# A change to a kernel

A Trainium2 kernel in raw Bass. Each change is traced through the code before it is run; then its result is given, and at the end why.

## The inputs

The reference program's inputs, by name, type and shape:

~~~text
x: float32 [100000, 16]
src: int32 [50000]
dst: int32 [50000]
edge_attr_2: float32 [50000, 2]
edge_attr_8: float32 [50000, 8]
edge_weight: float32 [50000]
node_vec1: float32 [100000, 1]
L0_gnn_weight: float32 [16]
L0_gnn_self_loop_weight: float32 []
L1_gnn_weight: float32 [4, 4, 16, 16]
L2_gnn_ln_g_n: float32 [16]
L2_gnn_ln_b_n: float32 [16]
L2_gnn_We_n: float32 [8, 128]
L2_gnn_be_n: float32 [128]
L2_gnn_Wr_n: float32 [16, 8]
L2_gnn_b_n: float32 [8]
L2_gnn_ln_g_r: float32 [16]
L2_gnn_ln_b_r: float32 [16]
L2_gnn_We_r: float32 [8, 128]
L2_gnn_be_r: float32 [128]
L2_gnn_Wr_r: float32 [16, 8]
L2_gnn_b_r: float32 [8]
L3_gnn_W_msg_tp: float32 [16, 8, 16]
L3_gnn_W_msg_lin: float32 [16, 16]
L3_gnn_W_upd_tp: float32 [16, 16, 16]
L3_gnn_W_upd_lin: float32 [16, 16]
~~~

## The kernel

This version passes the check below. Parts that the changes do not touch are left out, as marked.

~~~python
import concourse.bass as bass
from concourse import mybir
from contextlib import ExitStack
P = 128
N, E, D = 100000, 50000, 16
COLS = 784
NPAD = P * COLS
BC = 14
NB = COLS // BC
BW = BC * D
CH = 112
NCH = COLS // CH
CW = CH * D
PER = CH // BC
FULL = N // COLS
LAST = N - FULL * COLS
WIDE = FULL // 16 * 16
ET = E // P
REST = E - ET * P
EC = 392
VS, GS = 14, 28
NAT = ET + 1
T = 448
G = 8
GROUPS = T // G
RING = 4
ROUNDS = GROUPS // RING
FD, FS = 21, 13
D_EW, D_SRC, D_LO, D_HI, D_REV, D_FWD = 0, 1, 2, 3, 4, 12
S_FWD, S_UV, S_DST, S_LO, S_HI = 0, 8, 10, 11, 12
T2 = 8
A9 = T2 + 1
HALF = 8
ZW = 448
EPS = 1e-5
class Steps:
    def __init__(self, eng, sem):
        self.eng, self.sem, self.base, self.turn, self.per, self.k = eng, sem, 0, 0, 0, 0
    def begin(self, turn, per):
        self.turn, self.per, self.k = turn, per, 0
    def end(self, turns):
        assert self.k == self.per, (self.k, self.per)
        self.base += self.per * turns
        self.begin(0, 0)
    def close(self):
        self.base += self.k
        self.begin(0, 0)
    def did(self, instruction):
        self.k += 1
        instruction.then_inc(self.sem, 1)
    def settle(self):
        self.eng.wait_ge(self.sem, self.turn * self.per + (self.base + self.k))
def build_gnn(nc, x_in, src_in, dst_in, attr2_in, attr8_in, attr8_rev_in, ew_in, w0_in, slw_in, w1_in,
# ... lines 54 to 57 left out
    ALU, ACT, AX = mybir.AluOpType, mybir.ActivationFunctionType, mybir.AxisListType
    NORM_MSG = float((D * T2) ** -0.5)
    NORM_UPD = float((D * D) ** -0.5)
    NORM_LIN = float(D ** -0.5)
    ctx = ExitStack()
    with ctx:
        def sb(name, shape, dt=f32):
            return ctx.enter_context(nc.sbuf_tensor(name, shape, dt))
        def sem(name):
            return ctx.enter_context(nc.semaphore(name))
        table = nc.dram_tensor("table", (NPAD, D), f32)
        rec_by = [nc.dram_tensor("edges_by_dst", (P * T, FD), f32),
                  nc.dram_tensor("edges_by_src", (P * T, FS), f32)]
        scan = [nc.dram_tensor(f"scan{s}", (P, T * BW), f32) for s in range(2)]
        x = sb("x", [P, COLS * D])
        h = sb("h", [P, COLS * D])
        natD = sb("natD", [P, NAT * FD])
        natS = sb("natS", [P, NAT * FS])
        work = sb("work", [P, 9216])
        ident = sb("ident", [P, P])
# ... lines 78 to 85 left out
        keep = [sb(f"keep{s}", [P, T]) for s in range(2)]
# ... lines 87 to 105 left out
        at = 0
        def stage(words, dt=f32):
            nonlocal at
            at += words
            ap = x[:, at - words:at]
            return ap.bitcast(dt) if dt != f32 else ap
# ... lines 112 to 115 left out
        OH = h[:, 0:NB * EC // 2].bitcast(bf16).rearrange("p (j u) -> p j u", j=NB)
        JG = NB * GS
# ... lines 118 to 130 left out
        at_lo = [work[:, i * 1024:(i + 1) * 1024] for i in range(2)]
        spread = [work[:, 2048 + i * G * BW:2048 + (i + 1) * G * BW] for i in range(2)]
# ... lines 133 to 136 left out
        def late(words):
            nonlocal nat_at
            nat_at += words
            return natD[:, nat_at - words:nat_at]
# ... lines 141 to 144 left out
        Wfin = late(P)
# ... lines 146 to 148 left out
        prod = late(2048)
        rootT = late(4 * P)
        rootH = late(2 * P)
        W4 = W1
        uA, tA = prod[:, 0:CW], prod[:, 0:CW]
        assert nat_at <= NAT * FD, nat_at
        sq2 = natS[:, 0:CW]
        small2 = natS[:, 4096:4096 + 4 * CH]
        wide = [natS[:, i * 1024:(i + 1) * 1024] for i in range(4)]
        rt = work[:, 0:2 * CW]
        tC, tD = work[:, 2 * CW:3 * CW], work[:, 3 * CW:4 * CW]
        halves = [work[:, 4 * CW + i * 512:4 * CW + (i + 1) * 512] for i in range(4)]
        psK = ctx.enter_context(nc.psum_tensor("psK", [P, 2048], f32))
        psX = ctx.enter_context(nc.psum_tensor("psX", [P, 2048], f32))
        psT = psX[:, 0:512]
# ... lines 164 to 167 left out
        psQ = [psX[:, 0:1024], psX[:, 1024:2048]]
# ... lines 169 to 204 left out
        run_out = [sem(f"out{p}") for p in range(2)]
# ... lines 206 to 208 left out
                 ("floor", "center2", "square2", "varsum2"), ("scaled", "mixed", "varsum"),
                 ("scaled", "mixed", "relu", "floor", "center2", "square2", "varsum2")]
        nd = [{n: sem(f"n{l}_{n}") for n in nnames if n not in lacks[l]} for l in range(4)]
        unames = ("loadA", "filled", "emptied", "prod", "used", "half", "preact", "silu", "resid", "done")
        up = {n: sem(f"u_{n}") for n in unames}
        root_s = {n: sem(f"r_{n}") for n in ("rows", "rowsS", "sums", "added")}
        def v3(ap, f=D):
            return ap.rearrange("p (u f) -> p u f", f=f)
        def node_rows(t):
            return t.ap().rearrange("(p c) f -> p (c f)", p=P)
        def slots(s):
            return rec_by[s].ap().rearrange("(p t) f -> p (t f)", p=P)
        def at_chunk(t, c):
            return t[:, c * CW:(c + 1) * CW]
        FIELDS = [FD, FS]
        ORDER = [0, 1, 0, 1]
        LO, HI, ROW = [D_LO, S_LO], [D_HI, S_HI], [D_SRC, S_DST]
        def field(l, k, f, n=1):
            F = FIELDS[ORDER[l]]
            return v3(rec[k][:, 0:G * F], F)[:, :, f:f + n]
        GATHERED = 16 * G
        PAST_GATHERED = [l * ROUNDS * GATHERED for l in range(4)]
        PAST_REC = [l * ROUNDS * 16 for l in range(4)]
        PAST_OUT = [l * (GROUPS // 2) * 16 for l in range(4)]
        MASKS = 12
        CLEARED = 12
        IDS = 16 * 4
        ATTRS = 16 * 8
        SMALL = 16 * 2
        WEIGHTS = 16 * (2 + 8 * 13)
        LATE = 16 * 9
        NATIVE = 16 * NAT
        BLOCKS = [(0, 2), (2, 2), (4, 2), (6, 1)]
        QUADS = CH // 4
        DEEP = 4
        LAG = DEEP - 1
        PARTS = [(0, 4), (4, 3), (7, 4), (11, 3)]
        def bank_T(c, j):
            return 4 * c + j if c < 2 else 16 + 12 * (c - 2) + j
        def bank_S(c, j):
            return 8 + 12 * c + j if c < NCH - 1 else 4 + 12 * c + j
        def bank_U(c, j):
            return bank_S(c, j) + 4
        def products(q):
            return (wide[q % DEEP].rearrange("p (u k i) -> p u k i", k=D, i=D),
                    halves[q % DEEP].rearrange("p (u k i) -> p u k i", k=D, i=D // 2))
        block = ctx.enter_context(nc.Block())
        @block.sync
        def _(sp):
            def load(o, i, signal):
                sp.dma_start(o, i).then_inc(signal, 16)
            sp.wait_ge(cleared, CLEARED)
            with nc.allow_non_contiguous_dma(reason="the last column of edges and small weights"):
                for t, a in zip(ids, (dst_in, src_in)):
# ... lines 263 to 269 left out
                def empty(s):
                    sp.dma_start(slots(s).rearrange("p (k w) -> p k w", w=ZW),
                                 zeros[:, None, :].to_broadcast([P, FIELDS[s] * T // ZW, ZW]))\
                        .then_inc(zeroed[s], 16)
                empty(0)
                load(w0[:, :], w0_in[None, :].to_broadcast([P, D]), small_in)
                load(slw1[:, :], slw_in[None, :].to_broadcast([P, 1]), small_in)
                sp.wait_ge(unstaged, 1)
                sp.wait_ge(copied, 6)
                for a, b in ((0, WIDE), (WIDE, FULL)):
                    load(x[a:b, :], x_in[a * COLS:b * COLS, :].rearrange("(p c) f -> p (c f)", c=COLS), x_in_sem)
# ... lines 281 to 299 left out
                for l in range(4):
                    s, e = ORDER[l], ed[l]
                    F = FIELDS[s]
                    def fetch(k, g):
                        sp.dma_start(rec[k][:, 0:G * F], slots(s)[:, bass.ds(g * (G * F), G * F)])\
                            .then_inc(rec_in[k], 16)
                    def keep_run(k, g):
                        sp.wait_ge(e["run"], G * g + G)
                        sp.dma_start(scan[l % 2].ap()[:, bass.ds(g * (G * BW), G * BW)], acc[k % 2])\
                            .then_inc(run_out[k % 2], 16)
                    if l < 2:
                        sp.wait_ge(placed[l], NATIVE)
                    for k in range(RING):
                        fetch(k, k)
# ... lines 314 to 317 left out
                    def refill(k, g):
                        sp.wait_ge(e["spread"], g + 1)
                        sp.wait_ge(e["lo"], g + 1)
                        fetch(k, g + RING)
                    refill(0, 0)
# ... lines 323 to 331 left out
                    for p in range(2):
                        sp.wait_ge(run_out[p], PAST_OUT[l] + 16 * (GROUPS // 2))
                    for c in range(NCH):
                        if l < 3:
                            if c >= 2:
                                sp.wait_ge(nd[l + 1]["took" if l else "mixed"], c - 1)
                            to, signal = tin[c % 2], nd[l + 1][f"load{c % 2}"]
                        else:
                            if c >= 1:
                                sp.wait_ge(up["filled"], bank_T(c - 1, 3) + 1)
                            to, signal = tA, up["loadA"]
                        for j in range(0, PER):
                            t = sp.value_load(last[s][0:1, bass.ds(j + c * PER, 1)], min_val=0, max_val=T - 1)
                            sp.dma_start(to[:, bass.ds(j * BW, BW)], scan[l % 2].ap()[:, bass.ds(t * BW, BW)])\
                                .then_inc(signal, 16)
        @block.gpsimd
        def _(pool):
            pool.memset(ident[:, :], 0.0).then_inc(masks, 1)
            pool.memset(lower[:, :], 1.0).then_inc(masks, 1)
            pool.memset(rowmask[:, :], 1.0).then_inc(masks, 1)
            pool.memset(padmask[:, :], 1.0).then_inc(masks, 1)
            pool.memset(allones[:, :], 1.0).then_inc(masks, 1)
            pool.iota(iota1[:, :], pattern=[[1, P]], base=1, channel_multiplier=0,
                      allow_small_or_imprecise_dtypes=True).then_inc(masks, 1)
            pool.iota(iotaT, pattern=[[1, T]], base=0, channel_multiplier=0,
                      allow_small_or_imprecise_dtypes=True).then_inc(masks, 1)
            pool.wait_ge(masks, 4)
            pool.affine_select(out=ident[:, :], in_=ident[:, :], compare_op=ALU.not_equal, fill=1.0, base=0,
# ... lines 360 to 369 left out
            def place(s):
                F, nat = FIELDS[s], (natD, natS)[s]
                pool.wait_ge(zeroed[s], 16)
                pool.wait_ge(copied, 6)
                for v in range(VS):
                    pool.wait_ge(places[s], v + 1)
                    for u in range(v * GS, min(v * GS + GS, NAT)):
                        n = REST if u == ET else P
                        pool.indirect_dma_start(
                            out=rec_by[s].ap(), out_offset=bass.IndirectOffsetOnAxis(ap=pos[s][0:n, u:u + 1], axis=0),
                            in_=nat[0:n, u * F:(u + 1) * F], in_offset=None).then_inc(placed[s], 16)
# ... lines 381 to 385 left out
                def gather(k, i, first=False):
                    pool.wait_ge(rec_in[k], i * 16 + (PAST_REC[l] + 16))
                    if not first:
                        pool.wait_ge(used, i * RING + (k - RING + 1))
                    for u in range(G):
                        pool.indirect_dma_start(
                            out=rows[k][:, u * D:(u + 1) * D], out_offset=None, in_=table.ap(),
                            in_offset=bass.IndirectOffsetOnAxis(
                                ap=rec[k][:, u * F + f:u * F + f + 1].bitcast(i32), axis=0))\
                            .then_inc(gath[k], 16)
# ... lines 396 to 403 left out
            def finish(c):
                xs = x[:, bass.ds(c * CW, CW)]
                pool.wait_ge(up["emptied"], bank_U(c, 3) + 1)
                pool.wait_ge(up["resid"], c + 1)
                nc.gpsimd.tensor_tensor(xs, xs, tC, ALU.add).then_inc(up["done"], 1)
            def update(c, first):
                xs = x[:, bass.ds(c * CW, CW)]
                for q in range(QUADS):
                    if q == 17 and not first:
                        finish(c - 1)
                    if q == 21:
                        nc.gpsimd.tensor_tensor(xs, xs, h[:, bass.ds(c * CW, CW)], ALU.add).then_inc(up["resid"], 1)
                    w, hf = products(q)
                    pool.wait_ge(up["used"], c * QUADS + (q + 1))
                    nc.gpsimd.tensor_tensor(hf, w[:, :, :, 0:8], w[:, :, :, 8:16], ALU.add).then_inc(up["half"], 1)
# ... lines 419 to 422 left out
        def _(pe):
            pe.wait_ge(masks, MASKS)
            def count(s):
# ... lines 426 to 428 left out
                for w, ps in ((allones, psX), (lower, psK)):
# ... lines 430 to 434 left out
                    k.then_inc(counted, 1)
                pe.wait_ge(places[s], VS)
                nc.tensor.transpose(psK[:, 0:P], first128, ident[:, :]).then_inc(firstT, 1)
                pe.wait_ge(hits, s + 1)
                nc.tensor.matmul(psK[:, 512:512 + T], onesf, hitT, start=True, stop=True).then_inc(firstT, 1)
            count(0)
            count(1)
            pe.wait_ge(kept, 2)
            def spin(n):
                for _ in range(n):
                    nc.tensor.matmul(psT[:, 256:512], ident[:, :], keep[0][:, 0:256], start=True, stop=True)
            for l in range(4):
                e = ed[l]
                if l == 1:
                    pe.wait_ge(expanded, 1)
                if l == 1:
                    parts = [(0, 32 * m, 32, W1[:, m * 512:(m + 1) * 512]) for m in range(4)]
# ... lines 452 to 458 left out
                def sums_of(q, tiles):
                    par = q % 2
                    for t in tiles:
                        o = t // 2 * 512 + t % 2 * BW
                        nc.tensor.matmul(psK[:, o:o + BW], at_lo[par][:, t * P:(t + 1) * P],
                                         spread[par][:, t * BW:(t + 1) * BW], start=True, stop=True)\
                            .then_inc(e["summed"], 1)
                def sums(i, k, half, first=False):
                    q = i * RING + (k - 1)
                    if half == 0:
                        pe.wait_ge(e["spread"], q + 1)
                        pe.wait_ge(e["lo"], q + 1)
                    if not first:
                        pe.wait_ge(e["run"], q * G + (4 * half + 4 - G))
                    sums_of(q, range(4 * half, 4 * half + 4))
                def late_product(g, m):
                    s, row, high, w = parts[m]
                    if g == 1:
                        pe.wait_ge(e["used"], m + 1)
                    elif g > 1:
                        pe.wait_ge(e["run"], (g - 2) * G + 2 * (m - 1))
                    nc.tensor.matmul(psK[:, (m - 2) * 512:(m - 2) * 512 + w.shape[1]],
                                     featT[row:row + high, s * P:(s + 1) * P], w[row:row + high, :],
                                     start=True, stop=True).then_inc(e["prod"], 1)
                def upper_sums(g):
                    pe.wait_ge(e["spread"], g)
                    pe.wait_ge(e["lo"], g)
                    if g > 1:
                        pe.wait_ge(e["run"], (g - 1) * G)
                    sums_of(g - 1, range(4, 8))
                def lower_sums(g):
                    for b in range(2):
                        pe.wait_ge(e["used"], g * n + 3 + b)
                        sums_of(g - 1, (2 * b, 2 * b + 1))
                def product(i, k, m, first):
                    g = i * RING + k
                    s, row, high, w = parts[m]
                    if not first:
                        pe.wait_ge(e["used"], (g - 1) * n + (m + 1))
                    nc.tensor.matmul(psP[m % 2][:, 0:w.shape[1]], featT[row:row + high, s * P:(s + 1) * P],
                                     w[row:row + high, :],
                                     start=True, stop=True).then_inc(e["prod"], 1)
                def root_rows(i, k):
                    pe.wait_ge(root_s["rows"], i * RING + (k + 1))
                    for b in range(BLOCKS[k][1]):
                        nc.tensor.transpose(psT[:, 256 + b * P:256 + (b + 1) * P], rootH[:, b * P:(b + 1) * P],
                                            ident[:, :])
                def root_products(i, k, first):
                    g = i * RING + k
                    pe.wait_ge(root_s["rowsS"], g + 1)
                    if not first:
                        pe.wait_ge(root_s["added"], g)
                    for b in range(BLOCKS[k][1]):
                        for s in range(2):
                            kk = nc.tensor.matmul(psR[:, b * P:(b + 1) * P],
                                                  rootT[:, (2 * s + b) * P:(2 * s + b + 1) * P],
                                                  Wroot[s], start=s == 0, stop=s == 1)
                    kk.then_inc(root_s["sums"], 1)
# ... lines 517 to 550 left out
                if l == 1:
                    pe.wait_ge(late_in, LATE)
                    nc.tensor.matmul(psR[:, 0:256], mlinT[0:D, :], upd[0:D, :], start=True, stop=True)\
                        .then_inc(w4_psum, 1)
                    pe.wait_ge(w4_ready, 1)
            def next_bank(n):
                if n >= 4:
                    pe.wait_ge(up["emptied"], n - 3)
                return (n % 4) * 512
            def sum_rows(c, j):
                pe.wait_ge(up["loadA"], c * (16 * PER) + 16 * PER)
                o = next_bank(bank_T(c, j))
                b0, nb = PARTS[j]
                for b in range(nb):
                    k = nc.tensor.transpose(psK[:, o + b * P:o + (b + 1) * P], tA[:, (b0 + b) * P:(b0 + b + 1) * P],
                                            ident[:, :])
                k.then_inc(up["filled"], 1)
            def silu_rows(c, j):
                pe.wait_ge(up["silu"], 2 * c + (1 + j // 2))
                o = next_bank(bank_S(c, j))
                b0, nb = PARTS[j]
                for b in range(nb):
                    k = nc.tensor.transpose(psK[:, o + b * P:o + (b + 1) * P], tC[:, (b0 + b) * P:(b0 + b + 1) * P],
                                            ident[:, :])
                k.then_inc(up["filled"], 1)
            def step_update(c, j):
                o = next_bank(bank_U(c, j))
                b0, nb = PARTS[j]
                for b in range(nb):
                    k = nc.tensor.matmul(psK[:, o + b * P:o + (b + 1) * P],
                                         rt[:, CW + (b0 + b) * P:CW + (b0 + b + 1) * P], Wfin, start=True, stop=True)
                k.then_inc(up["filled"], 1)
            def step(c, first, last_one):
                for q in range(QUADS):
                    if not first:
                        if q in (1, 2, 6, 7):
                            silu_rows(c - 1, (1, 2, 6, 7).index(q))
                        if q in (9, 10, 12, 13):
                            step_update(c - 1, (9, 10, 12, 13).index(q))
                    if not last_one and q in (16, 18, 20, 22):
                        sum_rows(c + 1, (16, 18, 20, 22).index(q))
                    if q in (0, 8, 14, 22):
                        pe.wait_ge(up["emptied"], bank_T(c, (0, 8, 14, 22).index(q)) + 1)
                    if not first or q >= 2:
                        pe.wait_ge(up["used"], c * QUADS + (q - 1))
                    for j in range(2):
                        b, m = q // 2, 2 * (q % 2) + j
                        two = slice(32 * m, 32 * m + 32)
                        k = nc.tensor.matmul(psQ[q % 2][:, j * 512:(j + 1) * 512], rt[two, b * P:(b + 1) * P],
                                             W4[two, m * 512:(m + 1) * 512], start=True, stop=True)
                    k.then_inc(up["prod"], 1)
            for j in range(4):
                sum_rows(0, j)
            step(0, True, False)
            for c in range(1, NCH - 1):
                step(c, False, False)
            step(NCH - 1, False, True)
            for j in range(4):
                silu_rows(NCH - 1, j)
            for j in range(4):
                step_update(NCH - 1, j)
        @block.scalar
        def _(act):
            S = nc.scalar
            act.wait_ge(attrs_in, ATTRS)
            nd_, ns_ = v3(natD[:, :], FD), v3(natS[:, :], FS)
            S.activation(nd_[:, :, D_REV:D_REV + T2], v3(r8_s, T2)[:, 0:NAT, :], ACT.Copy).then_inc(copied, 1)
# ... lines 618 to 623 left out
            def square(n, c, which=""):
                act.wait_ge(n["center" + which], c + 1)
                S.activation(sq2 if which else sq[c % 2], at_chunk(h, c), ACT.Square).then_inc(n["square" + which], 1)
            def root(n, c):
                act.wait_ge(n["varsum"], c + 1)
                S.activation(sdevs[c % 2], var, ACT.Sqrt, bias=eps[:, :], scale=1.0 / D).then_inc(n["sdev"], 1)
            def store(n, c):
                act.wait_ge(n["norm"], c + 1)
                act.dma_start(at_chunk(node_rows(table), c), at_chunk(h, c)).then_inc(n["store"], 16)
            def nodes(l):
                n = nd[l]
                def scaled(c):
                    if c:
                        act.wait_ge(n["took"], c)
                    S.activation(mixb, at_chunk(h, c), ACT.Copy, scale=slw1[:, :]).then_inc(n["scaled"], 1)
                def relu(c):
                    act.wait_ge(n["mixed"], c + 1)
                    S.activation(mixb, mixb, ACT.Relu).then_inc(n["relu"], 1)
                if l == 2:
                    def root2(c):
                        act.wait_ge(n["varsum2"], c + 1)
                        S.activation(sdev2, total2, ACT.Sqrt).then_inc(n["sdev"], 1)
# ... lines 646 to 672 left out
            def edges(l):
                e = ed[l]
                def hat_factors(i, k):
                    hv = hats[k % 2][:, :].rearrange("p (u c n) -> p u c n", c=2, n=4)
                    for m in range(4):
                        a = S.activation(hv[:, :, :, m], field(l, k, S_UV, 2), ACT.Abs, scale=1.5,
                                         bias=hatb[:, m:m + 1])
                    a.then_inc(e["hatsraw"], 1)
                    act.wait_ge(e["hatsraw"], i * RING + (k + 1))
                    S.activation(hats[k % 2][:, :], hats[k % 2][:, :], ACT.Relu, scale=-1.0, bias=one[:, :])\
                        .then_inc(e["hats"], 1)
                def partition_of(i, k, started):
                    par = k % 2
                    if started:
                        act.wait_ge(e["summed"], i * (RING * G) + (k - 1) * G)
                    for t in range(G):
                        a = S.activation(at_lo[par][:, t * P:(t + 1) * P], iota1[:, :], ACT.Abs,
                                         bias=field(l, k, LO[ORDER[l]])[:, t, :])
                    a.then_inc(e["abs"], 1)
                    act.wait_ge(e["abs"], i * RING + (k + 1))
                    S.activation(at_lo[par], at_lo[par], ACT.Relu, scale=-1.0, bias=one[:, :]).then_inc(e["lo"], 1)
                def root_rows(i, k):
                    o, nb = BLOCKS[k]
                    S.activation(rootH[:, 0:nb * P], h[:, bass.ds(i * (7 * P) + o * P, nb * P)], ACT.Copy)\
                        .then_inc(root_s["rows"], 1)
                def features(i, k):
                    act.wait_ge(e["bandT"], i * RING + (k + 1))
                    ps = psT[:, (k % 2) * P:(k % 2 + 1) * P]
                    if l == 2:
                        for s in range(2):
                            a = S.activation(featT[:, s * P:(s + 1) * P], ps, ACT.Relu,
                                             scale=gains[s][:, :], bias=shifts[s][:, :])
                    else:
                        a = S.activation(featT[:, 0:P], ps, ACT.Copy)
                    a.then_inc(e["bandS"], 1)
                    if l == 2:
                        w = BLOCKS[k][1] * P
                        for s in range(2):
                            a = S.activation(rootT[:, 2 * s * P:2 * s * P + w], psT[:, 256:256 + w], ACT.Relu,
                                             scale=gains[s][:, :], bias=shifts[s][:, :])
                        a.then_inc(root_s["rowsS"], 1)
                        if k + 1 < RING:
                            root_rows(i, k + 1)
                def group(i, k, started=True):
                    if l == 2 and k == 0:
                        root_rows(i, k)
                    if l:
                        features(i, k)
                    act.wait_ge(rec_in[k], i * 16 + (PAST_REC[l] + 16))
                    if l == 1:
                        hat_factors(i, k)
                    partition_of(i, k, started)
                    if l == 3:
                        act.wait_ge(e["preact"], i * RING + (k + 1))
                        S.activation(raw[k % 2], basis, ACT.Silu, scale=NORM_MSG).then_inc(e["silu"], 1)
                for k in range(RING):
                    group(0, k, k >= 2)
                for i in range(1, ROUNDS):
                    for k in range(RING):
                        group(i, k)
            def expand():
                act.wait_ge(weights, WEIGHTS)
                for v in range(8):
                    m = rowmask[:, v:v + 1]
# ... lines 737 to 754 left out
            HW = CW // 2
            def emptied(n, out, j, scale=1.0):
                act.wait_ge(up["filled"], n + 1)
                b0, nb = PARTS[j]
                o = (n % 4) * 512
                return S.activation(out[:, b0 * P:(b0 + nb) * P], psK[:, o:o + nb * P], ACT.Copy, scale=scale)\
                    .then_inc(up["emptied"], 1)
            def copy_sums(c, j):
                if c:
                    act.wait_ge(up["prod"], (c - 1) * QUADS + (j // 2 + 1) * (QUADS // 2))
                emptied(bank_T(c, j), rt[:, 0:CW], j)
            def silu(c, half):
                act.wait_ge(up["preact"], 2 * c + (half + 1))
                S.activation(tC[:, half * HW:(half + 1) * HW], tD[:, half * HW:(half + 1) * HW], ACT.Silu,
                             scale=NORM_UPD).then_inc(up["silu"], 1)
            def move(c, j):
                emptied(bank_S(c, j), rt[:, CW:2 * CW], j)
            def take_update(c, j):
                emptied(bank_U(c, j), tC, j, NORM_LIN)
            def store_out(c):
                for a, b in ((0, WIDE), (WIDE, FULL)):
                    act.dma_start(out[a * COLS:b * COLS, :].rearrange("(p c) f -> p (c f)", c=COLS)
                                  [:, bass.ds(c * CW, CW)], x[a:b, bass.ds(c * CW, CW)]).then_inc(stored, 16)
            def step(c, first, last_one):
                if not first:
                    move(c - 1, 0)
                    move(c - 1, 1)
                    silu(c - 1, 1)
                    move(c - 1, 2)
                    move(c - 1, 3)
                    for j in range(4):
                        take_update(c - 1, j)
                if not last_one:
                    copy_sums(c + 1, 0)
                    copy_sums(c + 1, 1)
                if not first:
                    act.wait_ge(up["done"], c)
                silu(c, 0)
                if not first:
                    store_out(c - 1)
                if not last_one:
                    copy_sums(c + 1, 2)
                    copy_sums(c + 1, 3)
            for j in range(4):
                copy_sums(0, j)
            step(0, True, False)
            for c in range(1, NCH - 1):
                step(c, False, False)
            step(NCH - 1, False, True)
            move(NCH - 1, 0)
            move(NCH - 1, 1)
            silu(NCH - 1, 1)
            move(NCH - 1, 2)
            move(NCH - 1, 3)
            act.wait_ge(up["done"], NCH)
            store_out(NCH - 1)
            act.dma_start(out[FULL * COLS:N, :].rearrange("(p c) f -> p (c f)", p=1),
                          x[FULL:FULL + 1, 0:LAST * D]).then_inc(stored, 16)
            act.wait_ge(stored, 16 * (2 * NCH + 1))
        @block.vector
        def _(dve):
            V = nc.vector
            own = Steps(dve, dve_step)
            def clear(t, value=0.0):
                V.memset(t, value).then_inc(cleared, 1)
# ... lines 820 to 835 left out
            def bc(ap, f=D):
                return ap[:, :, None].to_broadcast([P, ap.shape[1], f])
# ... lines 838 to 859 left out
            def sort(s):
# ... lines 861 to 865 left out
                A, B, C, I = tiny
# ... lines 867 to 869 left out
                def b4(t):
                    return t.rearrange("p (b j) -> p b j", b=4)
# ... lines 872 to 923 left out
            def load_wait(n, c):
                dve.wait_ge(n[f"load{c % 2}"], 16 * PER * (c // 2 + 1))
            def mean_of(t, m):
                own.did(V.tensor_reduce(m, v3(t), AX.X, ALU.add))
            def center(t, m, c, done):
                V.scalar_tensor_tensor(v3(at_chunk(h, c)), bc(m), -1.0 / D, v3(t), ALU.mult, ALU.add).then_inc(done, 1)
# ... lines 930 to 933 left out
                def mix(c):
                    load_wait(n, c)
                    dve.wait_ge(n["scaled"], c + 1)
                    V.tensor_tensor(mixb, mixb, tin[c % 2], ALU.add).then_inc(n["mixed"], 1)
# ... lines 938 to 966 left out
            def nodes_twice(n):
                for c in range(NCH + 2):
# ... lines 969 to 995 left out
                    if c >= 2:
# ... lines 997 to 999 left out
                        own.settle()
                        V.tensor_tensor(v3(hs), v3(hs), bc(sdev2), ALU.mult).then_inc(n["norm"], 1)
                own.close()
            STEPS = [2, 3, 3, 1]
            def edges(l):
                s, e = ORDER[l], ed[l]
                def columns(i, k):
                    dve.wait_ge(rec_in[k], i * 16 + (PAST_REC[l] + 16))
                    own.did(V.tensor_tensor(v3(at_hi[k % 2][:, :], BC), iota14[:, None, :].to_broadcast([P, G, BC]),
                                            field(l, k, HI[s]).to_broadcast([P, G, BC]), ALU.is_equal))
                def spread_out(k):
                    par = k % 2
                    V.tensor_tensor(spread[par].rearrange("p (u c f) -> p u c f", c=BC, f=D),
                                    v3(at_hi[par][:, :], BC)[:, :, :, None].to_broadcast([P, G, BC, D]),
                                    v3(raw[par])[:, :, None, :].to_broadcast([P, G, BC, D]), ALU.mult)\
                        .then_inc(e["spread"], 1)
                def run(i, k, first=False, second=False):
                    q = i * RING + (k - 1)
                    par = (k - 1) % 2
                    for t in range(G):
                        if l in (1, 2):
                            if t == 0:
                                dve.wait_ge(e["summed"], q * G + G)
                        elif t % 4 == 0:
                            dve.wait_ge(e["summed"], q * G + (t + 4))
                        if t == 0 and not first and not second:
                            dve.wait_ge(run_out[par], i * 32 + (PAST_OUT[l] + 16 * ((k - 1) // 2)))
                        if t or not first:
                            dve.wait_ge(e["run"], q * G + t)
                        o = t // 2 * 512 + t % 2 * BW
                        was = acc[par][:, (t - 1) * BW:t * BW] if t else acc[1 - par][:, (G - 1) * BW:G * BW]
                        V.scalar_tensor_tensor(acc[par][:, t * BW:(t + 1) * BW], was,
                                               keep[s][:, bass.ds(q * G + t, 1)], psK[:, o:o + BW],
                                               ALU.mult, ALU.add).then_inc(e["run"], 1)
                def messages(i, k):
                    g = i * RING + k
                    par = k % 2
                    if l == 0:
                        dve.wait_ge(gath[k], i * GATHERED + (PAST_GATHERED[l] + GATHERED))
                        V.tensor_tensor(v3(raw[par]), v3(rows[k][:, :]),
                                        field(l, k, D_EW).to_broadcast([P, G, D]), ALU.mult).then_inc(e["taken"], 1)
                        columns(i, k)
                        dve.wait_ge(e["taken"], g + 1)
                        own.did(V.tensor_tensor(v3(raw[par]), v3(raw[par]),
                                                w0[:, None, :].to_broadcast([P, G, D]), ALU.mult))
                    elif l == 1:
# ... lines 1046 to 1052 left out
                        for m in range(4):
                            dve.wait_ge(e["prod"], g * 4 + (m + 1))
                            V.tensor_tensor(prod[:, m * 512:(m + 1) * 512].rearrange("p (u o k) -> p u o k", o=D, k=D),
                                            product_at[m].rearrange("p (u o k) -> p u o k", o=D, k=D),
# ... lines 1057 to 1102 left out
                def root(i, k):
                    o, nb = BLOCKS[k]
                    w = nb * P
                    xs = x[:, bass.ds(i * (7 * P) + o * P, w)]
                    g1 = i * RING + (k + 1)
                    dve.wait_ge(root_s["sums"], g1)
                    V.tensor_tensor(xs, xs, psR[:, 0:w], ALU.add).then_inc(root_s["added"], 1)
                    dve.wait_ge(root_s["added"], g1)
                    V.tensor_tensor(v3(xs), v3(xs), bias16[:, None, :].to_broadcast([P, nb * 8, D]), ALU.add)
# ... lines 1112 to 1135 left out
            for l in range(4):
# ... lines 1137 to 1144 left out
                        k = V.tensor_scalar(W4[:, v * 256:(v + 1) * 256].rearrange("p (k i) -> p i k", k=D),
                                            v3(psR[:, 0:256]), rowmask[:, v:v + 1], NORM_LIN, ALU.mult, ALU.mult)
                    k.then_inc(w4_ready, 1)
                edges(l)
            def halved(c, q):
                dve.wait_ge(up["half"], c * QUADS + (q + 1))
                k = V.tensor_reduce(v3(tD[:, 64 * q:64 * q + 64]), products(q)[1], AX.X, ALU.add)
                if (q + 1) % (QUADS // 2) == 0:
                    k.then_inc(up["preact"], 1)
            def update(c, first):
                for q in range(QUADS):
                    dve.wait_ge(up["prod"], c * QUADS + (q + 1))
                    V.tensor_tensor(products(q)[0], psQ[q % 2].rearrange("p (u k i) -> p u k i", k=D, i=D),
                                    v3(h[:, bass.ds(c * CW + 64 * q, 64)])[:, :, None, :].to_broadcast([P, 4, D, D]),
                                    ALU.mult).then_inc(up["used"], 1)
                    if q >= LAG:
                        if q == LAG and not first:
                            dve.wait_ge(up["silu"], 2 * c - 1)
                        if q == LAG + QUADS // 2 and not first:
                            dve.wait_ge(up["silu"], 2 * c)
                        halved(c, q - LAG)
                    elif not first:
# ... lines 1167 to 1170 left out
            for q in range(QUADS - LAG, QUADS):
                halved(NCH - 1, q)
            dve.wait_ge(up["resid"], NCH)
            for j, (b0, nb) in enumerate(PARTS):
                n = bank_U(NCH - 1, j)
                dve.wait_ge(up["filled"], n + 1)
                xs = x[:, (NCH - 1) * CW + b0 * P:(NCH - 1) * CW + (b0 + nb) * P]
                o = (n % 4) * 512
                k = V.scalar_tensor_tensor(xs, psK[:, o:o + nb * P], NORM_LIN, xs, ALU.mult, ALU.add)
            k.then_inc(up["done"], 1)
_INS = ["x", "src", "dst", "edge_attr_2", "edge_attr_8", "edge_attr_8_reversed", "edge_weight", "L0_gnn_weight",
# ... lines 1182 to 1185 left out
def kernel(**inputs):
# ... lines 1187 to 1193 left out
    for name in _INS:
# ... lines 1195 to 1197 left out
        args.append(nc.dram_tensor(f"in_{name}_dram", a.shape, _mybir.dt.from_np(a.dtype), kind="ExternalInput").ap())
    out = nc.dram_tensor("out_0_dram", (N, D), _mybir.dt.float32, kind="ExternalOutput").ap()
# ... lines 1200 to 1203 left out
~~~

## The check

Each version is built for the chip and then run in the instruction-level simulator with its race detector on. The run must end, and the outputs must be finite and agree with the reference within bounds. A version can fail by a data race, a semaphore race, a deadlock, NaN or inf, wrong values, a read of memory that it has not written, or a refusal by the build. The simulator fills memory that was never written with NaN and refuses most reads of bytes that still belong to an earlier tile.

## Change 1, to the kernel above

~~~diff
--- before.py
+++ after.py
@@ -8,6 +8,7 @@
 BC = 14
 NB = COLS // BC
 BW = BC * D
+HB = BW // 2
 CH = 112
 NCH = COLS // CH
 CW = CH * D
@@ -69,6 +70,7 @@
         rec_by = [nc.dram_tensor("edges_by_dst", (P * T, FD), f32),
                   nc.dram_tensor("edges_by_src", (P * T, FS), f32)]
         scan = [nc.dram_tensor(f"scan{s}", (P, T * BW), f32) for s in range(2)]
+        scan_by_column = nc.dram_tensor("scan_by_column", (HB, T * 2 * P), f32)
         x = sb("x", [P, COLS * D])
         h = sb("h", [P, COLS * D])
         natD = sb("natD", [P, NAT * FD])
@@ -150,14 +152,16 @@
         rootT = late(4 * P)
         rootH = late(2 * P)
         W4 = W1
-        uA, tA = prod[:, 0:CW], prod[:, 0:CW]
+        uA = prod[:, 0:CW]
         assert nat_at <= NAT * FD, nat_at
         sq2 = natS[:, 0:CW]
         small2 = natS[:, 4096:4096 + 4 * CH]
         wide = [natS[:, i * 1024:(i + 1) * 1024] for i in range(4)]
-        rt = work[:, 0:2 * CW]
-        tC, tD = work[:, 2 * CW:3 * CW], work[:, 3 * CW:4 * CW]
-        halves = [work[:, 4 * CW + i * 512:4 * CW + (i + 1) * 512] for i in range(4)]
+        sums_in = [work[0:HB, i * 2048:(i + 1) * 2048] for i in range(2)]
+        siluT, tC = work[:, 4096:4096 + CW], work[:, 4096 + CW:4096 + 2 * CW]
+        tD = natD[:, 2048:2048 + CW]
+        halves = [prod[:, i * 512:(i + 1) * 512] for i in range(4)]
+        acc_by_column = [natS[0:HB, i * 2048:(i + 1) * 2048] for i in range(2)]
         psK = ctx.enter_context(nc.psum_tensor("psK", [P, 2048], f32))
         psX = ctx.enter_context(nc.psum_tensor("psX", [P, 2048], f32))
         psT = psX[:, 0:512]
@@ -243,12 +247,10 @@
         DEEP = 4
         LAG = DEEP - 1
         PARTS = [(0, 4), (4, 3), (7, 4), (11, 3)]
-        def bank_T(c, j):
-            return 4 * c + j if c < 2 else 16 + 12 * (c - 2) + j
         def bank_S(c, j):
-            return 8 + 12 * c + j if c < NCH - 1 else 4 + 12 * c + j
+            return 8 * c + j
         def bank_U(c, j):
-            return bank_S(c, j) + 4
+            return 8 * c + 4 + j
         def products(q):
             return (wide[q % DEEP].rearrange("p (u k i) -> p u k i", k=D, i=D),
                     halves[q % DEEP].rearrange("p (u k i) -> p u k i", k=D, i=D // 2))
@@ -305,6 +307,10 @@
                             .then_inc(rec_in[k], 16)
                     def keep_run(k, g):
                         sp.wait_ge(e["run"], G * g + G)
+                        if l == 3:
+                            sp.dma_start(scan_by_column.ap()[:, g * 2048:(g + 1) * 2048], acc_by_column[k % 2])\
+                                .then_inc(run_out[k % 2], 16)
+                            return
                         sp.dma_start(scan[l % 2].ap()[:, bass.ds(g * (G * BW), G * BW)], acc[k % 2])\
                             .then_inc(run_out[k % 2], 16)
                     if l < 2:
@@ -337,12 +343,13 @@
                                 sp.wait_ge(nd[l + 1]["took" if l else "mixed"], c - 1)
                             to, signal = tin[c % 2], nd[l + 1][f"load{c % 2}"]
                         else:
-                            if c >= 1:
-                                sp.wait_ge(up["filled"], bank_T(c - 1, 3) + 1)
-                            to, signal = tA, up["loadA"]
+                            if c >= 2:
+                                sp.wait_ge(up["prod"], (c - 1) * QUADS)
+                            to, signal = sums_in[c % 2], up["loadA"]
+                        whole, w = (scan[l % 2], BW) if l < 3 else (scan_by_column, 2 * P)
                         for j in range(0, PER):
                             t = sp.value_load(last[s][0:1, bass.ds(j + c * PER, 1)], min_val=0, max_val=T - 1)
-                            sp.dma_start(to[:, bass.ds(j * BW, BW)], scan[l % 2].ap()[:, bass.ds(t * BW, BW)])\
+                            sp.dma_start(to[:, bass.ds(j * w, w)], whole.ap()[:, bass.ds(t * w, w)])\
                                 .then_inc(signal, 16)
         @block.gpsimd
         def _(pool):
@@ -459,6 +466,14 @@
                 def sums_of(q, tiles):
                     par = q % 2
                     for t in tiles:
+                        if l == 3:
+                            for half in range(2):
+                                o = t * 2 * P + half * P
+                                k = nc.tensor.matmul(psK[0:HB, o:o + P],
+                                                     spread[par][:, t * BW + half * HB:t * BW + (half + 1) * HB],
+                                                     at_lo[par][:, t * P:(t + 1) * P], start=True, stop=True)
+                            k.then_inc(e["summed"], 1)
+                            continue
                         o = t // 2 * 512 + t % 2 * BW
                         nc.tensor.matmul(psK[:, o:o + BW], at_lo[par][:, t * P:(t + 1) * P],
                                          spread[par][:, t * BW:(t + 1) * BW], start=True, stop=True)\
@@ -557,14 +572,6 @@
                 if n >= 4:
                     pe.wait_ge(up["emptied"], n - 3)
                 return (n % 4) * 512
-            def sum_rows(c, j):
-                pe.wait_ge(up["loadA"], c * (16 * PER) + 16 * PER)
-                o = next_bank(bank_T(c, j))
-                b0, nb = PARTS[j]
-                for b in range(nb):
-                    k = nc.tensor.transpose(psK[:, o + b * P:o + (b + 1) * P], tA[:, (b0 + b) * P:(b0 + b + 1) * P],
-                                            ident[:, :])
-                k.then_inc(up["filled"], 1)
             def silu_rows(c, j):
                 pe.wait_ge(up["silu"], 2 * c + (1 + j // 2))
                 o = next_bank(bank_S(c, j))
@@ -578,33 +585,30 @@
                 b0, nb = PARTS[j]
                 for b in range(nb):
                     k = nc.tensor.matmul(psK[:, o + b * P:o + (b + 1) * P],
-                                         rt[:, CW + (b0 + b) * P:CW + (b0 + b + 1) * P], Wfin, start=True, stop=True)
+                                         siluT[:, (b0 + b) * P:(b0 + b + 1) * P], Wfin, start=True, stop=True)
                 k.then_inc(up["filled"], 1)
-            def step(c, first, last_one):
+            def step(c, first):
                 for q in range(QUADS):
                     if not first:
                         if q in (1, 2, 6, 7):
                             silu_rows(c - 1, (1, 2, 6, 7).index(q))
                         if q in (9, 10, 12, 13):
                             step_update(c - 1, (9, 10, 12, 13).index(q))
-                    if not last_one and q in (16, 18, 20, 22):
-                        sum_rows(c + 1, (16, 18, 20, 22).index(q))
-                    if q in (0, 8, 14, 22):
-                        pe.wait_ge(up["emptied"], bank_T(c, (0, 8, 14, 22).index(q)) + 1)
+                    if q == 0:
+                        pe.wait_ge(up["loadA"], c * (16 * PER) + 16 * PER)
                     if not first or q >= 2:
                         pe.wait_ge(up["used"], c * QUADS + (q - 1))
-                    for j in range(2):
-                        b, m = q // 2, 2 * (q % 2) + j
-                        two = slice(32 * m, 32 * m + 32)
-                        k = nc.tensor.matmul(psQ[q % 2][:, j * 512:(j + 1) * 512], rt[two, b * P:(b + 1) * P],
-                                             W4[two, m * 512:(m + 1) * 512], start=True, stop=True)
+                    for at in range(2):
+                        n = 4 * q + 2 * at
+                        for m, wide_by in ((n, 2),) if n // 7 == (n + 1) // 7 else ((n, 1), (n + 1, 1)):
+                            o = at * 512 + (m - n) * 256
+                            k = nc.tensor.matmul(psQ[q % 2][:, o:o + wide_by * 256],
+                                                 sums_in[c % 2][:, m // 7 * P:(m // 7 + 1) * P],
+                                                 W4[0:HB, m % 7 * 256:(m % 7 + wide_by) * 256], start=True, stop=True)
                     k.then_inc(up["prod"], 1)
-            for j in range(4):
-                sum_rows(0, j)
-            step(0, True, False)
-            for c in range(1, NCH - 1):
-                step(c, False, False)
-            step(NCH - 1, False, True)
+            step(0, True)
+            for c in range(1, NCH):
+                step(c, False)
             for j in range(4):
                 silu_rows(NCH - 1, j)
             for j in range(4):
@@ -759,23 +763,19 @@
                 o = (n % 4) * 512
                 return S.activation(out[:, b0 * P:(b0 + nb) * P], psK[:, o:o + nb * P], ACT.Copy, scale=scale)\
                     .then_inc(up["emptied"], 1)
-            def copy_sums(c, j):
-                if c:
-                    act.wait_ge(up["prod"], (c - 1) * QUADS + (j // 2 + 1) * (QUADS // 2))
-                emptied(bank_T(c, j), rt[:, 0:CW], j)
             def silu(c, half):
                 act.wait_ge(up["preact"], 2 * c + (half + 1))
                 S.activation(tC[:, half * HW:(half + 1) * HW], tD[:, half * HW:(half + 1) * HW], ACT.Silu,
                              scale=NORM_UPD).then_inc(up["silu"], 1)
             def move(c, j):
-                emptied(bank_S(c, j), rt[:, CW:2 * CW], j)
+                emptied(bank_S(c, j), siluT, j)
             def take_update(c, j):
                 emptied(bank_U(c, j), tC, j, NORM_LIN)
             def store_out(c):
                 for a, b in ((0, WIDE), (WIDE, FULL)):
                     act.dma_start(out[a * COLS:b * COLS, :].rearrange("(p c) f -> p (c f)", c=COLS)
                                   [:, bass.ds(c * CW, CW)], x[a:b, bass.ds(c * CW, CW)]).then_inc(stored, 16)
-            def step(c, first, last_one):
+            def step(c, first):
                 if not first:
                     move(c - 1, 0)
                     move(c - 1, 1)
@@ -784,23 +784,14 @@
                     move(c - 1, 3)
                     for j in range(4):
                         take_update(c - 1, j)
-                if not last_one:
-                    copy_sums(c + 1, 0)
-                    copy_sums(c + 1, 1)
                 if not first:
                     act.wait_ge(up["done"], c)
                 silu(c, 0)
                 if not first:
                     store_out(c - 1)
-                if not last_one:
-                    copy_sums(c + 1, 2)
-                    copy_sums(c + 1, 3)
-            for j in range(4):
-                copy_sums(0, j)
-            step(0, True, False)
-            for c in range(1, NCH - 1):
-                step(c, False, False)
-            step(NCH - 1, False, True)
+            step(0, True)
+            for c in range(1, NCH):
+                step(c, False)
             move(NCH - 1, 0)
             move(NCH - 1, 1)
             silu(NCH - 1, 1)
@@ -1026,6 +1017,15 @@
                             dve.wait_ge(run_out[par], i * 32 + (PAST_OUT[l] + 16 * ((k - 1) // 2)))
                         if t or not first:
                             dve.wait_ge(e["run"], q * G + t)
+                        if l == 3:
+                            w = 2 * P
+                            of = acc_by_column
+                            was = of[par][:, (t - 1) * w:t * w] if t else of[1 - par][:, (G - 1) * w:G * w]
+                            V.scalar_tensor_tensor(of[par][:, t * w:(t + 1) * w], was,
+                                                   keep[s][0:HB, q * G + t:q * G + t + 1],
+                                                   psK[0:HB, t * w:(t + 1) * w], ALU.mult, ALU.add)\
+                                .then_inc(e["run"], 1)
+                            continue
                         o = t // 2 * 512 + t % 2 * BW
                         was = acc[par][:, (t - 1) * BW:t * BW] if t else acc[1 - par][:, (G - 1) * BW:G * BW]
                         V.scalar_tensor_tensor(acc[par][:, t * BW:(t + 1) * BW], was,
@@ -1145,6 +1145,10 @@
                         k = V.tensor_scalar(W4[:, v * 256:(v + 1) * 256].rearrange("p (k i) -> p i k", k=D),
                                             v3(psR[:, 0:256]), rowmask[:, v:v + 1], NORM_LIN, ALU.mult, ALU.mult)
                     k.then_inc(w4_ready, 1)
+                if l == 3:
+                    own.did(V.memset(acc_by_column[1], 0.0))
+                    own.settle()
+                    own.close()
                 edges(l)
             def halved(c, q):
                 dve.wait_ge(up["half"], c * QUADS + (q + 1))
~~~

### Trace

**Step 1. Hunks in order.**
1. `HB = BW // 2` = 112.
2. New DRAM tensor `scan_by_column` (112, 448·256).
3. `tA` and `rt` go. `sums_in` = two buffers `work[0:112, 0:2048]` and `[2048:4096]`; `siluT` = work 4096:5888; `tC` = work 5888:7680; `tD` = natD 2048:3840; `halves` = `prod`; `acc_by_column` = natS[0:112] at 0:2048 and 2048:4096.
4. `bank_T` goes; `bank_S` = 8c+j, `bank_U` = 8c+4+j.
5. `keep_run` for l = 3 stores `acc_by_column[k % 2]`, signal `run_out[k % 2]`.
6. Chunk loads for l = 3: guard `c >= 2` on `up["prod"]`, target `sums_in[c % 2]`, signal still `up["loadA"]`.
7. `sums_of` for l = 3: operands swapped, psK[0:112], two matmuls a tile.
8. PE `sum_rows` goes; `step` waits `loadA` at q = 0 and multiplies from `sums_in` and `W4[0:HB]`.
9. ACT `copy_sums` goes; `move` writes `siluT`.
10. DVE `run` has an l = 3 form; a memset of `acc_by_column[1]` before `edges(3)`.

**Step 2. Edge sums for l = 3.** The stationary operand is `spread[par][:, t*BW + half*HB ...]`, 128 × 112, and the moving one is `at_lo`, 128 × 128. Output is 112 × 128 at `o = t*2*P + half*P`. t = 0 gives 0 and 128, t = 3 gives 768 and 896, t = 7 gives 1792 and 1920, ending at 2048. No matmul crosses a 512-word bank, and each has `start=True`, so nothing accumulates across them. Bank of tile t is still t // 2, so a half of four tiles is two banks. The run wait `q * G + (4 * half + 4 - G)` and the DVE wait `q * G + (t + 4)` keep their counts: `summed` rises once a tile, on the second matmul. The Trainium skill's TensorE page says matmuls complete in program order, so that increment covers both. Closed.

**Step 3. The scan.** q = 0, t = 0 has par = 0 and reads `of[1][:, 1792:2048]`. Is it written? `V.memset(acc_by_column[1], 0.0)` with `own.settle()` does it first. t = 1 reads tile 0 after `run` ≥ 1. Tile 8 writes buffer 1 and reads the last 256 words of buffer 0. At q = 2, `run_out[0]` holds the overwrite until the store of q = 0 has finished. Shapes are 112 × 256 throughout. `keep[s][0:HB, ...]` is a per-partition scalar; whether it is uniform over partitions lies in `sort`, partly left out, but a flag that says whether a tile continues its block is a property of the tile. Does natS still feed a scatter? `sp.wait_ge(placed[l], NATIVE)` at l = 1 precedes the records that DVE consumed before this. Closed.

**Step 4. The store.** g = 0 writes columns 0:2048, g = 55 writes 112640:114688, and T·256 = 114688. It stays in bounds, 16 increments each, so the final `run_out` count of 28·16 per parity over `PAST_OUT` still holds.

**Step 5. Memory for the update.** `sums_in` covers `at_lo` and part of `spread`. SP loads only after both `run_out` totals, which follow every `run`, which follow every `summed`. The PE reads are over. `wide` covers `acc_by_column`: DVE writes it after `prod` ≥ 1, behind `loadA`, behind `run_out`. `siluT` and `tC` are disjoint from `sums_in`. `tD` at natD 2048:3840 may share words with other `late` tensors; those lines are left out, and no conflict can be shown.

**Step 6. The products.** q = 0: n = 0 and 2, wide 2 each. q = 1: n = 4, then n = 6; 6 // 7 = 0 and 7 // 7 = 1, so two narrow matmuls, block 0 with `W4` columns 1536:1792 and block 1 with 0:256, at o = 512 and 768. q = 27: n = 108 and 110, block 15, W4 slices m % 7 = 3 and 5, ending at 1792. `W4` column block v is masked by `rowmask[:, v:v + 1]`, whose 16-row groups match the seven columns × 16 features in 112 partitions. Outputs land as column 4q + offset, as `products(q)` expects. Closed.

**Step 7. Banks after `bank_T`.** PE order for chunk c: S0..S3 then U0..U3, n = 8c..8c+7. ACT: move 0, 1, 2, 3, then four `take_update`, the same order. `next_bank(8)` waits `emptied` ≥ 5, which frees bank 0. `finish` waits 8c+8. The last chunk's U tiles are read by DVE at `bank_U`. For psK at n = 0, the last runs precede `loadA`. Closed. `siluT` rewritten by `move(c)` follows `take_update(c-1)`, which saw `filled` of the reading matmuls. Closed.

**Step 8. Reuse of `sums_in`.** For c = 2, SP waits `prod` ≥ 28: all of chunk 0's products. For c = 6 it waits 140, chunks 0 to 4. The overwrite is guarded.

**Step 9. Does `loadA` ≥ 128 mean chunk 0 has landed?** PE at q = 0 of c = 0 waits `c * (16 * PER) + 16 * PER` = 128. SP issues eight DMAs for c = 0, 8·16 = 128. The guard is only `if c >= 2`, so the eight for c = 1 go out at once, also `.then_inc(signal, 16)` with `signal = up["loadA"]`. Up to 256 increments are in flight against a wait for 128. Issue order on SP does not settle it: the Trainium skill's DMA page says that a DMA's engines finish independently, that two in-flight DMAs sharing one semaphore can satisfy a wait before the first has landed, and to use one semaphore per in-flight slot. An example: 120 increments from chunk 0 plus 8 early ones from chunk 1 make 128, while `sums_in[0]` is incomplete.

**Step 10. Was this so before?** The removed guard was `c >= 1` on `up["filled"]` for chunk c-1, which in turn had waited for all of chunk c-1's `loadA`. Only one chunk was ever in flight. For l < 3, where two are in flight, the signals are `load0` and `load1` by parity; only `loadA` stayed single. Later trips repeat the problem: loads of c = 2 start after `prod` ≥ 28, while chunk 1's may still run, and PE waits 256.

**Step 11. Weighing.** The layout change, PSUM banks and buffer guards close. The double-buffered loads share one counter, and chunk 1's increments can meet chunk 0's wait at the first trip. It leaves the PE read of `sums_in[0]` unordered as well, but the root is the wait met by different increments, and the wait comes before that read. The forecast is a semaphore race on `up["loadA"]`.

Verdict before the run: it fails with a semaphore race (chance of passing: 6 in 100).

### Result

The version failed with a semaphore race.

~~~text
SemaphoreRace: PE (I-19952) waits for semaphore $213 u_loadA >= 128, which can be met by SP (I-3668) (incremented it to 16), SP (I-3682) (incremented it to 32), SP (I-3696) (incremented it to 48), SP (I-3710) (incremented it to 64), SP (I-3724) (incremented it to 80), SP (I-3738) (incremented it to 96), SP (I-3752) (incremented it to 112), SP (I-3766) (incremented it to 128) and also by SP (I-3696) (incremented it to 48), SP (I-3710) (incremented it to 64), SP (I-3724) (incremented it to 80), SP (I-3738) (incremented it to 96), SP (I-3752) (incremented it to 112), SP (I-3766) (incremented it to 128), SP (I-3780) (incremented it to 144), SP (I-3794) (incremented it to 160): on hardware the wait may pass after either.
~~~

## Trying a fix

Step 9 found it. PE (I-19952) is chunk 0's wait for 128; SP I-3668 to I-3766 are chunk 0's eight loads, while I-3780 and I-3794, chunk 1's first two, can replace I-3668 and I-3682. Each `sums_in` buffer needs its own `up` semaphore and count.

~~~diff
--- before.py
+++ after.py
@@ -214,5 +214,5 @@
                  ("scaled", "mixed", "relu", "floor", "center2", "square2", "varsum2")]
         nd = [{n: sem(f"n{l}_{n}") for n in nnames if n not in lacks[l]} for l in range(4)]
-        unames = ("loadA", "filled", "emptied", "prod", "used", "half", "preact", "silu", "resid", "done")
+        unames = ("load0", "load1", "filled", "emptied", "prod", "used", "half", "preact", "silu", "resid", "done")
         up = {n: sem(f"u_{n}") for n in unames}
         root_s = {n: sem(f"r_{n}") for n in ("rows", "rowsS", "sums", "added")}
@@ -346,5 +346,5 @@
                             if c >= 2:
                                 sp.wait_ge(up["prod"], (c - 1) * QUADS)
-                            to, signal = sums_in[c % 2], up["loadA"]
+                            to, signal = sums_in[c % 2], up[f"load{c % 2}"]
                         whole, w = (scan[l % 2], BW) if l < 3 else (scan_by_column, 2 * P)
                         for j in range(0, PER):
@@ -596,5 +596,5 @@
                             step_update(c - 1, (9, 10, 12, 13).index(q))
                     if q == 0:
-                        pe.wait_ge(up["loadA"], c * (16 * PER) + 16 * PER)
+                        pe.wait_ge(up[f"load{c % 2}"], 16 * PER * (c // 2 + 1))
                     if not first or q >= 2:
                         pe.wait_ge(up["used"], c * QUADS + (q - 1))
~~~

Chunk 0 waits for 128 on `load0`, which chunk 1 never raises. Chunk 2 raises it only after `prod` reaches 28, behind that wait, and then the wait is for 256; `load1` follows the same rule. One more semaphore is needed, and $213 leaves some room below 256. The remaining risk is a fault hidden until now, above all `tD` on natD words whose other users are left out. Other guards recount correctly, so passing is likelier. Chance of passing: 82 in 100.

The patched version passed the check.

The pass confirms that one counter per `sums_in` buffer cures the fault; the patched version was not run on a chip. It keeps both chunks in flight, adds no wait and gives up nothing of the change. The forecast's doubt about `tD` rested on left-out lines, and the check reported no fault there. No run tested the other hunks alone. The printed code shows no other place to mend.

## Why change 1 failed

The rule is the one that step 9 takes from the Trainium skill's DMA page: DMAs finish independently, so each in-flight slot needs its own semaphore when a wait counts the loads of one slot only. Before the change, `c >= 1` with `up["filled"]` kept a single chunk in flight on `loadA`.

A chip could be harmed too: the page reports stale data from such sharing on trn2, in one test program. This kernel was not run there.

The trace in hindsight. The forecast was right. Step 9 decided it, and step 10 correctly named the removed `up["filled"]` guard and the parity semaphores of the earlier layers. Step 9's example mixes partial increments, 120 plus 8; the message exchanges whole DMAs, six plus two, which is the same shortfall. Step 3 took `keep` to be alike on all partitions, which rests on `sort`, partly left out. Step 5 left the place of `tD` open for left-out lines and did not examine `halves`, now in `prod`. The failing run does not settle these; the patched version, which keeps the same layout, passed the check, and that settles them for the simulator only. The trace named no second independent fault, and none showed after the patch.

To carry over. When a change turns a single-buffered DMA load into a double-buffered one, check whether both slots' loads can be in flight while a wait counts those of one slot only. If so, split the signal by slot as well as the buffer. Hold a slot's next loads until its previous full count was waited for.
